# A change to a kernel

A Trainium2 kernel in raw Bass. Each change is traced through the code before it is run; then its result is given, and at the end why.

## The inputs

From the reference program:

~~~python
kernel_name = 'mk_xattn_ffn_d2_seqx_r8_3fcbf3'
~~~

The reference program's inputs, by name, type and shape:

~~~text
x: float32 [8, 128, 512]
ctx_4096: float32 [8, 128, 512]
mask_BxSxS2_bk0: bool [8, 128, 128]
L0_xattn_position_bias: float32 [32, 128, 128]
L0_xattn_ln_weight: float32 [512]
L0_xattn_w_q: float32 [4096, 512]
L0_xattn_w_k: float32 [4096, 512]
L0_xattn_w_v: float32 [4096, 512]
L0_xattn_w_out: float32 [512, 4096]
L0_ffn_weight: float32 [512, 512]
L1_xattn_Wq: float32 [512, 512]
L1_xattn_Wk: float32 [512, 128]
L1_xattn_Wv: float32 [512, 128]
L1_xattn_Wo: float32 [512, 512]
L1_ffn_lora_A: float32 [8, 16, 512]
L1_ffn_lora_B: float32 [8, 512, 16]
L1_ffn_W: float32 [512, 512]
L1_ffn_bias: float32 [512]
L1_ffn_lora_weights: float32 [8]
~~~

## The kernel

This version passes the check below. Parts that the changes do not touch are left out, as marked.

~~~python
from contextlib import ExitStack
import concourse.bass as bass
from concourse import mybir
F32 = mybir.dt.float32
F32R = mybir.dt.float32r
BF16 = mybir.dt.bfloat16
F16 = mybir.dt.float16
U8 = mybir.dt.uint8
U32 = mybir.dt.uint32
ALU = mybir.AluOpType
ACT = mybir.ActivationFunctionType
AX_X = mybir.AxisListType.X
P = 128
B = 8
TOK = B * P
D = 512
DC = D // P
H0 = 32
GH = 2
G = H0 // GH
PAIRS = B // 2
U = 2 * GH
UC = U * P
STEPS = G * PAIRS
PER_LOOP = 2 * PAIRS
LOOPS = STEPS // PER_LOOP
HALF = TOK // 2
WCOLS = DC * GH * P
EPS = 1e-5
NEG = 1e30
QMAX = 127.0
ROUND = 1.5 * 2.0 ** 23
H1, HD1, KVH = 32, 16, 8
HPC = P // HD1
SCALE1 = float(HD1) ** -0.5
LORA_SCALE = 2.0
TINY = 1e-30
def wait(eng, sem, count):
    if isinstance(count, int) and count <= 0:
        return
    eng.wait_ge(sem, count)
def build_program(nc, x, ctxT, w0, pos_bias, mask, lnw, ffn_w, wq1, wkv1, wo1, lora_a,
                  lora_b, lora_w, w1T, bias1, out):
    with ExitStack() as whole:
        def sem(name):
            return whole.enter_context(nc.semaphore(name))
        def psum(name):
            return whole.enter_context(nc.psum_tensor(name, [P, UC], F32))
        def sb(name, shape, dt, stack=whole):
            return stack.enter_context(nc.sbuf_tensor(name, shape, dt))
        banks = [psum(f"bank{i}") for i in range(8)]
        pQ, pK, pV, pS, pT, pA = banks[:6]
        pY = banks[6:]
        ident = sb("ident", [P, P], F32)
        identb = sb("identb", [P, P], BF16)
        y = sb("y", [P, B, D], F32)
        cT = [sb(f"cT_{n}", [P, DC, TOK], F32R) for n in ("hi", "lo")]
        craw = sb("craw", [P, 2, DC, HALF], F32)
        wscale = sb("wscale", [P, DC], F32)
        winv = sb("winv", [P, DC], F32)
        mhalf = sb("mhalf", [P, B], F32)
        loraw = sb("loraw", [P, 1], F32)
        st1 = [sb(f"st1_{i}", [P, 2, 6], F32) for i in range(3)]
        mv1 = [sb(f"mv1_{i}", [P, 2, 2], F32) for i in range(3)]
        ve1 = [sb(f"ve1_{i}", [P, 2], F32) for i in range(3)]
        rs1 = [sb(f"rs1_{i}", [P, 2], F32) for i in range(3)]
        amax = sb("amax", [P, 2], F32)
        ascale = sb("ascale", [P, 2], F32)
        ainv = sb("ainv", [P, 2], F32)
        wv0 = [sb(f"wv0_{n}", [P, DC, GH * P], F32R) for n in ("hi", "lo")]
        def bank_of(b):
            return banks[3 + b % 3]
        l0 = ExitStack()
        def s0(name, shape, dt):
            return sb(name, shape, dt, l0)
        wv = [wv0, [s0(f"wv1_{n}", [P, DC, GH * P], F32R) for n in ("hi", "lo")]]
        xT = [s0(f"xT_{n}", [P, DC, TOK], F32R) for n in ("hi", "lo")]
        wq = [s0(f"wq_{n}", [P, GH, DC, P], F32R) for n in ("hi", "lo")]
        wk = [s0(f"wk_{n}", [P, GH, DC, P], F32R) for n in ("hi", "lo")]
        wo = [[s0(f"wo{i}_{n}", [P, GH, D], F32R) for n in ("hi", "lo")] for i in range(2)]
        raw = {m: s0(f"raw_{m}", [P, WCOLS], F32) for m in "qkvo"}
        qT = s0("qT", [P, GH, TOK], F32)
        kT = s0("kT", [P, GH, TOK], F32)
        V = s0("V", [P, B, GH * P], F32)
        pb = [s0(f"pb{i}", [P, GH, P], F32) for i in range(2)]
        mb = s0("mb", [P, B, P], F32)
        seen = s0("seen", [P, B], F32)
        comb = s0("comb", [P, 2, GH, P], F32)
        S = s0("S", [P, 2, GH, P], F32)
        Pr = s0("Pr", [P, U, P], F32)
        PT = s0("PT", [P, UC], F32)
        aT = [s0(f"aT_{n}", [P, U, P], F32R) for n in ("hi", "lo")]
        nmax = s0("nmax", [P, U], F32)
        ssum = s0("ssum", [P, U], F32)
        rsum = s0("rsum", [P, U], F32)
        def tiles4(flat):
            return flat.rearrange("p (b n) -> p b n", b=4)
        hx = [tiles4(qT[:, :, :].rearrange("p h n -> p (h n)")), tiles4(craw[:, 0].rearrange("p c n -> p (c n)"))]
        xn = [tiles4(V[:, :, :].rearrange("p b n -> p (b n)")), tiles4(craw[:, 1].rearrange("p c n -> p (c n)"))]
        mask8 = s0("mask8", [P, B, P], U8)
        lnwb = Pr[:, :, :].rearrange("p u n -> p (u n)")
        st6 = s0("st6", [P, B, 6], F32)
        mv = s0("mv", [P, B, 2], F32)
        ve = s0("ve", [P, B], F32)
        rs = s0("rs", [P, B], F32)
        rve = s0("rve", [P, B], F32)
        vn = s0("vn", [P, B], F32)
        mse = s0("mse", [P, B], F32)
        r2 = s0("r2", [P, B], F32)
        w_in = {m: sem(f"w_in_{m}") for m in "qkvo"}
        pb_in = [sem(f"pb_in{i}") for i in range(2)]
        c_in = [sem(f"c_in{i}") for i in range(4)]
        x_in = [sem(f"x_in{i}") for i in range(4)]
        mask_in, lnw_in = sem("mask_in"), sem("lnw_in")
        split = {m: sem(f"split_{m}") for m in "qkvo"}
        w_hi = sem("w_hi")
        hi0, c_hi, c_split = sem("hi0"), sem("c_hi"), sem("c_split")
        half_set, ident0, ident_done = sem("half_set"), sem("ident0"), sem("ident_done")
        mb_done, stat_done, aggr_done, ve_done = sem("mb_done"), sem("stat_done"), sem("aggr_done"), sem("ve_done")
        rs_done, h_done, rve_done, mse_done = sem("rs_done"), sem("h_done"), sem("rve_done"), sem("mse_done")
        r2_done, xn_done, xt_done = sem("r2_done"), sem("xn_done"), sem("xt_done")
        xhi_done, x_split, y_init = sem("xhi_done"), sem("x_split"), sem("y_init")
        q_done, k_done, v_done = sem("q_done"), sem("k_done"), sem("v_done")
        q_out, k_out, v_out = sem("q_out"), sem("k_out"), sem("v_out")
        comb_done, sc_done, biased, maxed = sem("comb_done"), sem("sc_done"), sem("biased"), sem("maxed")
        exp_done, recip_done, rsum_done, normed = sem("exp_done"), sem("recip_done"), sem("rsum_done"), sem("normed")
        t_done, pt_out, pv_done = sem("t_done"), sem("pt_out"), sem("pv_done")
        ahi_done, a_split, o_done, y_added = sem("ahi_done"), sem("a_split"), sem("o_done"), sem("y_added")
        stored = sem("stored")
        l0.close()
        k1T = [sb(f"k1T_{n}", [P, TOK], F32R) for n in ("hi", "lo")]
        ones = sb("ones", [P, P], F32)
        wsdiag = sb("wsdiag", [P, DC * P], F32)
        wq1s = [sb(f"l1_wq_{n}", [P, DC, D], F32R) for n in ("hi", "lo")]
        hA = sb("hA", [P, 2, D], F32)
        hB = sb("hB", [P, 2, D], F32)
        xq = sb("xq", [P, 2, D], BF16)
        xqT = sb("xqT", [P, 2, DC, P], BF16)
# ... lines 139 to 156 left out
        rsum1 = sb("rsum1", [P, H1], F32)
        kbd = [c[:, :, :].rearrange("p a n -> p (a n)").rearrange("p (s g k) -> p s g k", s=4, g=KVH) for c in cT]
        small_raw = craw[:, 0].rearrange("p c n -> p (c n)")
        wkv_raw, la, lb = small_raw[:, 0:2 * D], small_raw[:, 2 * D:3 * D], small_raw[:, 3 * D:4 * D]
        big_raw = craw[:, 1]
        wkv1s = wv[0]
        M, PTB, OB, SC = banks[0:2], banks[2:4], banks[4:6], banks[6:8]
# ... lines 164 to 182 left out
        MISC = ("ffn_w", "v_transpose", "lora", "ffn_transpose", "ffn_product", "transpose", "q_product", "o_transpose", "wo_product", "w1_product")
        UNITS = 2 * DC
        ALL_UNITS = UNITS * B
        early = [("stats", 0, 0), ("quant", 0), ("ffn_w", 0), ("ffn_w", 1), ("ffn_w", 2), ("ffn_w", 3),
                 ("ffn_transpose", 0), ("ffn_product", 0), ("ffn_product", 1), ("v_transpose", 0), ("v_transpose", 1)]
        early += [("stats", 0, 1), ("norm2", 0)]
        plan = [("transpose", 0, 2), ("transpose", 1, 2), ("lora", 0), ("lora", 1), ("q_product", 0, 0),
                ("q_product", 0, 1), ("scores", 0), ("scores", 1), ("exps", 0)]
# ... lines 191 to 197 left out
        for b in range(B):
            for i, item in enumerate([("o_norm", b), ("o_transpose", b), ("wo_product", b), ("stats", b, 2),
                                      ("norm3", b), ("transpose", b, 3), ("w1_product", b)]):
                beside[UNITS * (b + 1) + i] += [item]
        for p in range(1, PAIRS):
            for i, item in ((0, ("stats", p, 0)), (1, ("quant", p)), (3, ("ffn_transpose", p)),
                            (4, ("ffn_product", 2 * p)), (4, ("ffn_product", 2 * p + 1)), (7, ("stats", p, 1)),
                            (8, ("norm2", p)), (9, ("transpose", 2 * p, 2)), (9, ("transpose", 2 * p + 1, 2)),
                            (11, ("q_product", p, 0)), (13, ("q_product", p, 1))):
# ... lines 207 to 218 left out
        all_tasks = early + plan
        stats_order = [item for item in all_tasks if item[0] == "stats"]
        for item in all_tasks:
            if item[0] in MISC:
                misc_at[item] = len(misc_at)
        def left(item):
            k = misc_at[item]
            return m_out[k % 2], k // 2 + 1
        def copied_by_dve(n):
            return n % 4 == 3
        block = whole.enter_context(nc.Block())
        def stat_cols(item):
            return slice(item[1] % 2, item[1] % 2 + 1) if item[2] == 2 else slice(0, 2)
        def is_last(it):
            return isinstance(it, int) and it == LOOPS - 1
        def steps(eng, step):
            for u in range(PER_LOOP):
                step(0, u)
            with eng.Fori(1, LOOPS - 1) as it:
                for u in range(PER_LOOP):
                    step(it, u)
            for u in range(PER_LOOP):
                step(LOOPS - 1, u)
        def qk_task(u):
            s = u % PAIRS
            return s % 2, (1 if s < 2 else 0)
        def c_part(i):
            return slice(2 * (i % 2), 2 * (i % 2) + 2), slice(i // 2 * HALF, (i // 2 + 1) * HALF)
        @block.sync
        def _(sp):
            def load(m, g, count):
                wait(sp, split[m], count)
                src = w0[bass.ds(g * 4 + "qkvo".index(m), 1)].rearrange("a p n -> p (a n)")
                sp.dma_start(raw[m][:, :], src).then_inc(w_in[m], 16)
            def load_x(i):
                sp.dma_start(y[:, 2 * i:2 * i + 2, :], x[2 * i:2 * i + 2].rearrange("b p d -> p b d")).then_inc(x_in[i], 16)
            def load_c(i):
                chunks = slice(2 * (i % 2), 2 * (i % 2) + 2)
                sp.dma_start(craw[:, i // 2, chunks], ctxT[:, i // 2, chunks]).then_inc(c_in[i], 16)
            load_x(0)
            load_x(1)
# ... lines 260 to 279 left out
            sp.dma_start(big_raw, ffn_w).then_inc(ffn_in, 16)
            def group(it, par):
                g = it * 2 + par
                if not is_last(it):
                    load("v", g + 2, g + 2)
                if not (is_last(it) and par == 1):
                    load("q", g + 1, 2 * (g + 1))
                    load("k", g + 1, 2 * (g + 1))
                    load("o", g + 1, g + 1)
                    wait(sp, comb_done, PAIRS * g)
                    sp.dma_start(pb[1 - par][:, :, :],
                                 pos_bias[bass.ds(g + 1, 1)].rearrange("a p h k -> p (a h) k"))\
                        .then_inc(pb_in[1 - par], 16)
            for par in range(2):
                group(0, par)
            with sp.Fori(1, LOOPS - 1) as it:
                for par in range(2):
                    group(it, par)
            for par in range(2):
                group(LOOPS - 1, par)
            for w, names, landed in ((wq1, "qk", wq1_in), (wo1, "vo", wo1_in)):
                for i, m in enumerate(names):
                    sp.wait_ge(split[m], 2 * G if w is wq1 else G)
                    sp.dma_start(raw[m][:, :].rearrange("p (c n) -> p c n", c=2), w[:, 2 * i:2 * i + 2]).then_inc(landed, 16)
            sp.wait_ge(*left(("ffn_w", DC - 1)))
            sp.dma_start(big_raw, w1T).then_inc(w1_in, 16)
            sp.wait_ge(q_done, STEPS)
            sp.wait_ge(k_done, STEPS)
            sp.dma_start(biasb[:, :], bias1.partition_broadcast(P)).then_inc(bias_in, 16)
            sp.wait_ge(k1_split, 2)
# ... lines 310 to 326 left out
        def _(pool):
            pool.memset(ident[:, :], 0.0).then_inc(ident0, 1)
            pool.memset(mhalf[:, :], -0.5).then_inc(half_set, 1)
            pool.wait_ge(ident0, 1)
            pool.affine_select(out=ident[:, :], in_=ident[:, :], compare_op=ALU.not_equal, fill=1.0,
                               base=0, pattern=[[-1, P]], channel_multiplier=1).then_inc(ident_done, 1)
            pool.wait_ge(half_set, 1)
            pool.wait_ge(ident_done, 1)
            pool.tensor_copy(identb[:, :], ident[:, :]).then_inc(ident_done, 1)
            def powers(half):
                tiles = slice(4 * half, 4 * half + 4)
                pool.wait_ge(ve_done, half + 1)
                pool.tensor_tensor(rs[:, tiles], ve[:, tiles], mhalf[:, tiles], ALU.pow).then_inc(rs_done, 1)
                pool.wait_ge(mse_done, half + 1)
                pool.tensor_tensor(r2[:, tiles], mse[:, tiles], mhalf[:, tiles], ALU.pow).then_inc(r2_done, 1)
            def start_y(tiles):
                for b in tiles:
                    pool.wait_ge(h_done, b + 1)
                    pool.tensor_tensor(y[:, b, :], y[:, b, :], hx[b // 4][:, b % 4, :], ALU.add).then_inc(y_init, 1)
            powers(0)
            start_y((0, 1))
            powers(1)
            start_y(range(2, B))
            pool.wait_ge(mb_done, 2)
            def step(it, u):
                t, par, s = it * PER_LOOP + u, u // PAIRS, u % PAIRS
                if s == 0:
                    wait(pool, pb_in[par], 16 * (it + 1))
                wait(pool, biased, t)
                pool.tensor_tensor(comb[:, :, :, :],
                                   pb[par][:, :, :].unsqueeze(1).to_broadcast([P, 2, GH, P]),
                                   mb[:, 2 * s:2 * s + 2, :].unsqueeze(2).to_broadcast([P, 2, GH, P]),
                                   ALU.add).then_inc(comb_done, 1)
            steps(pool, step)
            pool.wait_ge(q_done, STEPS)
            pool.memset(ones[:, :], 1.0).then_inc(pchain, 1)
            pool.wait_ge(wmax_done, 1)
            for c in range(DC):
                pool.tensor_tensor(wsdiag[:, c * P:(c + 1) * P], ident[:, :], wscale[:, c:c + 1].to_broadcast([P, P]),
                                   ALU.mult).then_inc(diag_done, 1)
            n = 0
            for item in all_tasks:
                kind = item[0]
                if item == ("ffn_product", 0):
                    pool.wait_ge(kv_done, 4)
                    for c in cT:
                        pool.memset(c[:, :, :].bitcast(F32), 0.0).then_inc(pchain, 1)
                    pool.wait_ge(pchain, 3)
                    pool.sem_inc(zeroed, 1)
                if kind == "stats":
                    n += 1
                    cols = stat_cols(item)
                    pool.wait_ge(ve1_done, n)
                    pool.tensor_tensor(rs1[item[2]][:, cols], ve1[item[2]][:, cols], mhalf[:, cols], ALU.pow)\
                        .then_inc(rs1_done, 1)
                elif kind == "ffn_product":
# ... lines 383 to 391 left out
        def _(act):
            def copy(dst, src, done):
                act.activation(dst, src, ACT.Copy).then_inc(done, 1)
            def evac_qk(done, n, bank, dst, h, half, said):
                wait(act, done, n)
                copy(dst[:, h, half * HALF:(half + 1) * HALF], bank[:, :], said)
            def evac_v(n, s):
                wait(act, v_done, n)
                copy(V[:, 2 * s:2 * s + 2, :], pV[:, :].rearrange("p (b n) -> p b n", b=2), v_out)
            def hi_c(i):
                act.wait_ge(c_in[i], 16)
                chunks, cols = c_part(i)
                copy(cT[0][:, chunks, cols], craw[:, i // 2, chunks], c_hi)
            def hi_x(b):
                act.wait_ge(xt_done, b + 1)
                copy(xT[0][:, :, b * P:(b + 1) * P], bank_of(b)[:, :].rearrange("p (c n) -> p c n", c=DC), xhi_done)
            act.wait_ge(w_in["k"], 16)
            copy(flat4(wk[0]), raw["k"][:, :], hi0)
            hi_c(0)
            hi_c(1)
            act.wait_ge(w_in["v"], 16)
            copy(flat3(wv[0][0]), raw["v"][:, :], hi0)
            for b in range(4):
                hi_x(b)
            act.wait_ge(w_in["q"], 16)
            copy(flat4(wq[0]), raw["q"][:, :], hi0)
            evac_qk(k_done, 1, pK, kT, 0, 0, k_out)
            evac_qk(k_done, 2, pK, kT, 1, 0, k_out)
            hi_c(2)
            hi_c(3)
            act.wait_ge(xt_done, 4)
            evac_v(1, 0)
            evac_v(2, 1)
            act.wait_ge(y_init, 4)
            evac_qk(q_done, 1, pQ, qT, 0, 0, q_out)
            evac_qk(q_done, 2, pQ, qT, 1, 0, q_out)
            for b in range(4, B):
                hi_x(b)
            evac_v(3, 2)
            evac_v(4, 3)
            act.wait_ge(w_in["v"], 32)
            copy(flat3(wv[1][0]), raw["v"][:, :], hi0)
            act.wait_ge(w_in["o"], 16)
            copy(flat3(wo[0][0]), raw["o"][:, :], hi0)
            def task(item):
                kind = item[0]
                n = item[1] if len(item) > 1 else 0
                if kind in MISC:
                    k = misc_at[item]
                    m = M[k % 2]
                if kind in ("transpose", "o_transpose"):
                    dst = oT if kind == "o_transpose" else x3T
                    w = slice(0, P)
                    if kind == "transpose" and item[2] == 2:
                        dst, w = x2T, slice((n % 2) * P, (n % 2 + 1) * P)
                    act.wait_ge(m_done, k + 1)
                    copy(dst[0][:, :, w], m[:, :].rearrange("p (c n) -> p c n", c=DC), m_hi)
                elif kind == "q_product":
                    act.wait_ge(m_done, k + 1)
                    c = 2 * item[2]
                    act.activation(q1T[n % 2][0][:, c:c + 2, :], m[:, :].rearrange("p (c n) -> p c n", c=2), ACT.Copy,
                                   scale=SCALE1).then_inc(m_hi, 1)
                elif kind == "ffn_w":
                    act.wait_ge(m_done, k + 1)
                    copy(ffnT[:, n, :], m[:, :], m_out[k % 2])
                elif kind == "v_transpose":
                    act.wait_ge(m_done, k + 1)
                    copy(v1[:, 4 * n:4 * n + 4, :], m[:, :].rearrange("p (b n) -> p b n", b=4), m_out[k % 2])
                elif kind == "wq_split":
                    act.wait_ge(wq1_in, 32)
                    act.wait_ge(q_done, STEPS)
                    copy(wq1s[0][:, 2 * n:2 * n + 2, :], raw["qk"[n]][:, :].rearrange("p (c n) -> p c n", c=2), wq1_hi)
                elif kind == "wo_split":
                    act.wait_ge(wo1_in, 32)
                    act.wait_ge(o_done, STEPS)
                    copy(wo1s[0][:, 2 * n:2 * n + 2, :], raw["vo"[n]][:, :].rearrange("p (c n) -> p c n", c=2), wo1_hi)
                elif kind == "w1_split":
                    act.wait_ge(w1_merged, n + 1)
                    copy(w1s[0][:, n, :], big_raw[:, n, :], w1_hi)
                elif kind == "exps":
                    act.wait_ge(max1_done, n + 1)
                    wait(act, t1_done, n - 1)
                    if n % UNITS == 0:
                        wait(act, o1_done, n // UNITS - 1)
                    for i in range(U):
                        j = n % UNITS * U + i
                        act.activation(Pr1[:, n % 2, i, :], SC[n % 2][:, i * P:(i + 1) * P], ACT.Exp,
                                       bias=nm1[:, n % 2, i:i + 1], accum_out=sum1[:, n // UNITS % 2, j:j + 1])\
                            .then_inc(exp1_done, 1)
                elif kind == "probs_t" and not copied_by_dve(n):
                    act.wait_ge(t1_done, n + 1)
                    wait(act, pv1_done, n - 1)
                    copy(PT1[:, n % 2, :], PTB[n % 2][:, :], pt1_out[n % 2])
            def step(it, u):
                t, s = it * PER_LOOP + u, u % PAIRS
                wait(act, maxed, t + 1)
                for i in range(U):
                    act.activation(Pr[:, i, :], S[:, i // GH, i % GH, :], ACT.Exp, bias=nmax[:, i:i + 1],
                                   accum_out=ssum[:, i:i + 1]).then_inc(exp_done, 1)
                h, half = qk_task(u)
                if not (is_last(it) and u >= PER_LOOP - 2):
                    evac_qk(q_done, t + 3, pQ, qT, h, half, q_out)
                    evac_qk(k_done, t + 3, pK, kT, h, half, k_out)
                elif s == 2:
                    for i in range(2):
                        act.wait_ge(kv_done, i + 3)
                        copy(v1T[:, i * HALF:(i + 1) * HALF], banks[i][:, :], v1_out)
                else:
                    task(("ffn_w", 2))
                    task(("ffn_w", 3))
                if is_last(it) and u == PAIRS:
                    act.wait_ge(small_in, 48)
                    act.wait_ge(v_done, STEPS)
# ... lines 505 to 509 left out
                copy(aT[0][:, :, :], pA[:, :].rearrange("p (u n) -> p u n", u=U), ahi_done)
                if not (is_last(it) and u >= PAIRS):
                    evac_v(t + 5, s)
                elif s < 2:
                    act.wait_ge(kv_done, s + 1)
                    copy(k1T[0][:, s * HALF:(s + 1) * HALF], pV[:, :], k1_hi)
                elif s == 2:
                    task(("ffn_w", 0))
# ... lines 518 to 529 left out
        def _(pe):
            TERMS = [(0, 0), (0, 1), (1, 0)]
            def project(bank, w, acts, h, half, done):
                n = 0
                for a, b in TERMS:
                    for c in range(DC):
                        mm = pe.matmul(bank[:, :], w[a][:, h, c, :], acts[b][:, c, half * HALF:(half + 1) * HALF],
                                       start=(n == 0), stop=(n == 3 * DC - 1))
                        n += 1
                mm.then_inc(done, 1)
            def project_kv(bank, cols, half):
                n = 0
                for a, b in TERMS:
                    for c in range(DC):
                        mm = pe.matmul(bank[:, :], wkv1s[a][:, c, cols], cT[b][:, c, half * HALF:(half + 1) * HALF],
                                       start=(n == 0), stop=(n == 3 * DC - 1))
                        n += 1
                mm.then_inc(kv_done, 1)
            def v_part(par, s, todo):
                for n in todo:
                    i, k = divmod(n, 3 * DC)
                    (a, w), c = TERMS[k // DC], k % DC
                    b = 2 * s + i
                    mm = pe.matmul(pV[:, i * GH * P:(i + 1) * GH * P], cT[a][:, c, b * P:(b + 1) * P],
                                   wv[par][w][:, c, :], start=(k == 0), stop=(k == 3 * DC - 1))
                return mm
            def transpose_x(half):
                for i in range(4):
                    b = 4 * half + i
                    pe.wait_ge(xn_done, b + 1)
                    wait(pe, x_split, b - 2)
                    for c in range(DC):
                        mm = pe.transpose(bank_of(b)[:, c * P:(c + 1) * P], xn[half][:, i, c * P:(c + 1) * P], ident[:, :])
                    mm.then_inc(xt_done, 1)
            def first_v(s):
                wait(pe, v_out, s)
                v_part(0, s, range(6 * DC)).then_inc(v_done, 1)
            pe.wait_ge(ident_done, 1)
            transpose_x(0)
            pe.wait_ge(split["k"], 2)
            pe.wait_ge(c_split, 2)
            project(pK, wk, cT, 0, 0, k_done)
            pe.wait_ge(k_out, 1)
            project(pK, wk, cT, 1, 0, k_done)
            pe.wait_ge(split["v"], 1)
            first_v(0)
            pe.wait_ge(split["q"], 2)
            pe.wait_ge(x_split, 4)
            project(pQ, wq, xT, 0, 0, q_done)
            first_v(1)
            pe.wait_ge(q_out, 1)
            project(pQ, wq, xT, 1, 0, q_done)
            transpose_x(1)
            pe.wait_ge(c_split, 4)
            first_v(2)
            first_v(3)
            def task(item):
                kind = item[0]
                n = item[1] if len(item) > 1 else 0
                if kind in MISC:
                    k = misc_at[item]
                    m = M[k % 2]
                    if k < 2:
                        pe.wait_ge(v1_out, k + 1)
                    wait(pe, m_out[k % 2], k // 2)
                if kind == "ffn_transpose":
                    pe.wait_ge(xq_done, n + 1)
                    for i in range(2):
                        for c in range(DC):
                            j = i * DC + c
                            mm = pe.transpose(m[:, :].bitcast(BF16)[:, j * P:(j + 1) * P], xq[:, i, c * P:(c + 1) * P], identb[:, :])
                    mm.then_inc(m_done, 1)
                elif kind == "ffn_product":
                    if n == 0:
                        pe.wait_ge(*left(("ffn_w", DC - 1)))
                    pe.wait_ge(*left(("ffn_transpose", n // 2)))
# ... lines 606 to 678 left out
                    if kind == "wo_product":
                        src, w1, before = oT, wo1s, ("o_transpose", n)
                        pe.wait_ge(wo1_split, 2)
                    else:
                        src, w1, before = x3T, w1s, ("transpose", n, 3)
                        pe.wait_ge(w1_split, DC)
                    pe.wait_ge(*left(before))
                    j = 0
                    for a, w in TERMS:
                        for c in range(DC):
                            mm = pe.matmul(m[:, :], src[a][:, c, :], w1[w][:, c, :], start=(j == 0), stop=(j == 3 * DC - 1))
                            j += 1
                    mm.then_inc(m_done, 1)
            def step(it, u):
                t, par, s = it * PER_LOOP + u, u // PAIRS, u % PAIRS
                g = it * 2 + par
                last = is_last(it)
                n = min(t + 2, STEPS) if isinstance(t, int) else t + 2
                wait(pe, q_out, n)
                wait(pe, k_out, n)
                wait(pe, biased, t)
                if isinstance(it, int) and t == 0:
                    pe.wait_ge(x_split, B)
                for i in range(U):
                    b, h = 2 * s + i // GH, i % GH
                    mm = pe.matmul(pS[:, i * P:(i + 1) * P], qT[:, h, b * P:(b + 1) * P],
                                   kT[:, h, b * P:(b + 1) * P], start=True, stop=True)
                mm.then_inc(sc_done, 1)
                if not (last and u >= PER_LOOP - 2):
                    h, half = qk_task(u)
                    if s >= 2:
                        wait(pe, split["q"], 2 * (g + 1) + h + 1)
                        wait(pe, split["k"], 2 * (g + 1) + h + 1)
                    project(pQ, wq, xT, h, half, q_done)
                    project(pK, wk, cT, h, half, k_done)
                elif s == 2:
                    pe.wait_ge(q_out, STEPS)
                    pe.wait_ge(k_out, STEPS)
                    for i in range(2):
                        project_kv(banks[i], slice(P, 2 * P), i)
                else:
                    for c in (2, 3):
                        task(("ffn_w", c))
                    task(("ffn_transpose", 0))
                wait(pe, normed, t + 1)
                for i in range(U):
                    mm = pe.transpose(pT[:, i * P:(i + 1) * P], Pr[:, i, :], ident[:, :])
                mm.then_inc(t_done, 1)
                has_v = not (last and par == 1)
                if has_v:
                    if s == 0:
                        wait(pe, split["v"], g + 2)
                    wait(pe, v_out, t + 4)
                    v_part(1 - par, s, range(8))
# ... lines 733 to 762 left out
                if s == 0:
                    wait(pe, split["o"], g + 1)
                wait(pe, a_split, t + 1)
                wait(pe, y_added, 2 * t)
                for i in range(2):
                    n = 0
                    for a, w in TERMS:
                        for h in range(GH):
                            mm = pe.matmul(pY[i][:, :], aT[a][:, i * GH + h, :], wo[par][w][:, h, :],
                                           start=(n == 0), stop=(n == 3 * GH - 1))
                            n += 1
# ... lines 774 to 778 left out
        def _(dve):
            def sub_hi(dst, src, hi, done, n=1):
                dve.tensor_tensor(dst, src, hi.bitcast(F32), ALU.subtract).then_inc(done, n)
            def lo_c(i):
                dve.wait_ge(c_hi, i + 1)
                chunks, cols = c_part(i)
                sub_hi(cT[1][:, chunks, cols], craw[:, i // 2, chunks], cT[0][:, chunks, cols], c_split)
            def stats(half):
                for b in range(4 * half, 4 * half + 4):
                    if b % 2 == 0:
                        dve.wait_ge(x_in[b // 2], 16)
                    dve.bn_stats(st6[:, b, :], y[:, b, :]).then_inc(stat_done, 1)
                for b in range(4 * half, 4 * half + 4):
                    dve.wait_ge(stat_done, b + 1)
                    dve.bn_aggr(mv[:, b, :], st6[:, b, :]).then_inc(aggr_done, 1)
                tiles = slice(4 * half, 4 * half + 4)
                dve.wait_ge(aggr_done, 4 * half + 4)
                dve.tensor_scalar(ve[:, tiles], mv[:, tiles, 1], EPS, None, ALU.add).then_inc(ve_done, 1)
                dve.wait_ge(ve_done, half + 1)
                dve.reciprocal(rve[:, tiles], ve[:, tiles]).then_inc(rve_done, 1)
                dve.wait_ge(rve_done, 2 * half + 1)
                dve.tensor_tensor(vn[:, tiles], mv[:, tiles, 1], rve[:, tiles], ALU.mult).then_inc(rve_done, 1)
                dve.wait_ge(rve_done, 2 * half + 2)
                dve.tensor_scalar(mse[:, tiles], vn[:, tiles], EPS, None, ALU.add).then_inc(mse_done, 1)
            def layernorm(half):
                dve.wait_ge(rs_done, half + 1)
                for b in range(4 * half, 4 * half + 4):
                    dve.tensor_scalar(hx[half][:, b % 4, :], y[:, b, :], mv[:, b, 0:1], rs[:, b:b + 1],
                                      ALU.subtract, ALU.mult).then_inc(h_done, 1)
            def rmsnorm(half):
                dve.wait_ge(r2_done, half + 1)
                dve.wait_ge(lnw_in, 16)
                for b in range(4 * half, 4 * half + 4):
                    dve.wait_ge(h_done, b + 1)
                    dve.scalar_tensor_tensor(xn[half][:, b % 4, :], hx[half][:, b % 4, :], r2[:, b:b + 1], lnwb,
                                             ALU.mult, ALU.mult).then_inc(xn_done, 1)
            def lo_x(half):
                for b in range(4 * half, 4 * half + 4):
                    dve.wait_ge(xhi_done, b + 1)
                    sub_hi(xT[1][:, :, b * P:(b + 1) * P], bank_of(b)[:, :].rearrange("p (c n) -> p c n", c=DC),
                           xT[0][:, :, b * P:(b + 1) * P], x_split)
            stats(0)
            dve.wait_ge(hi0, 1)
            sub_hi(flat4(wk[1]), raw["k"][:, :], flat4(wk[0]), split["k"], 2)
            layernorm(0)
            rmsnorm(0)
            lo_c(0)
            lo_c(1)
            stats(1)
            dve.wait_ge(hi0, 2)
            sub_hi(flat3(wv[0][1]), raw["v"][:, :], flat3(wv[0][0]), split["v"])
            lo_x(0)
            dve.wait_ge(c_split, 2)
            layernorm(1)
            dve.wait_ge(hi0, 3)
            sub_hi(flat4(wq[1]), raw["q"][:, :], flat4(wq[0]), split["q"], 2)
            lo_c(2)
            lo_c(3)
            dve.wait_ge(c_split, 4)
            rmsnorm(1)
            dve.wait_ge(mask_in, 16)
            dve.tensor_reduce(seen[:, :], mask8[:, :, :], AX_X, ALU.max).then_inc(mb_done, 1)
            dve.tensor_scalar(mb[:, :, :], mask8[:, :, :], NEG, -NEG, ALU.mult, ALU.add).then_inc(mb_done, 1)
            lo_x(1)
            def split_more():
                dve.wait_ge(hi0, 4)
                sub_hi(flat3(wv[1][1]), raw["v"][:, :], flat3(wv[1][0]), split["v"])
                dve.wait_ge(hi0, 5)
                sub_hi(flat3(wo[0][1]), raw["o"][:, :], flat3(wo[0][0]), split["o"])
            def round_ffn():
                dve.wait_ge(ffn_in, 16)
                dve.tensor_reduce(winv[:, :], big_raw, AX_X, ALU.max, apply_absolute_value=True).then_inc(wq_chain, 1)
                dve.wait_ge(wq_chain, 1)
                dve.tensor_scalar(wscale[:, :], winv[:, :], 1.0 / QMAX, TINY, ALU.mult, ALU.max).then_inc(wmax_done, 1)
                dve.wait_ge(wmax_done, 1)
                dve.reciprocal(winv[:, :], wscale[:, :]).then_inc(wq_chain, 1)
                dve.wait_ge(wq_chain, 2)
                for c in range(DC):
                    dve.tensor_scalar(big_raw[:, c, :], big_raw[:, c, :], winv[:, c:c + 1], ROUND, ALU.mult, ALU.add)\
                        .then_inc(wq_chain, 1)
                dve.wait_ge(wq_chain, 2 + DC)
                dve.tensor_scalar(big_raw, big_raw, ROUND, None, ALU.subtract).then_inc(wmax_done, 1)
            def add_y(o_count, s, i):
                wait(dve, o_done, o_count)
                b = 2 * s + i
                dve.tensor_tensor(y[:, b, :], pY[i][:, :], y[:, b, :], ALU.add).then_inc(y_added, 1)
            links = [0]
            def link(ins):
                links[0] += 1
                ins.then_inc(chain, 1)
                dve.wait_ge(chain, links[0])
            his = [0]
            def quant_end(p):
                for i in range(2):
                    dve.tensor_scalar(hA[:, i, :], hA[:, i, :], ainv[:, i:i + 1], ROUND, ALU.mult, ALU.add)\
                        .then_inc(chain, 1)
                links[0] += 2
                dve.wait_ge(chain, links[0])
                dve.tensor_scalar(xq[:, :, :], hA[:, :, :], ROUND, None, ALU.subtract).then_inc(xq_done, 1)
            def task(item):
                kind = item[0]
                n = item[1] if len(item) > 1 else 0
                if kind in MISC:
                    k = misc_at[item]
                    m = M[k % 2]
                if kind == "stats":
                    w = item[2]
                    tiles = (n,) if w == 2 else (2 * n, 2 * n + 1)
# ... lines 887 to 899 left out
                    dve.wait_ge(chain, links[0])
                    cols = stat_cols(item)
                    dve.tensor_scalar(ve1[w][:, cols], mv1[w][:, cols, 1], EPS, None, ALU.add).then_inc(ve1_done, 1)
                elif kind in ("quant", "norm2", "norm3"):
                    w = ("quant", "norm2", "norm3").index(kind)
                    before = {"quant": ("stats", n, 0), "norm2": ("stats", n, 1), "norm3": ("stats", n, 2)}[kind]
                    dve.wait_ge(rs1_done, 1 + stats_order.index(before))
                    for b in ((n,) if w == 2 else (2 * n, 2 * n + 1)):
                        h = (hA[:, b % 2, :], hB[:, b % 2, :], hC[:, :])[w]
                        dve.tensor_scalar(h, y[:, b, :], mv1[w][:, b % 2, 0:1], rs1[w][:, b % 2:b % 2 + 1],
                                          ALU.subtract, ALU.mult).then_inc((chain, hB_done, hC_done)[w], 1)
                    if kind == "quant":
                        links[0] += 2
# ... lines 913 to 936 left out
                elif kind == "w1_split":
                    dve.wait_ge(w1_hi, n + 1)
                    dve.wait_ge(wo1_split, 2)
                    sub_hi(w1s[1][:, n, :], big_raw[:, n, :], w1s[0][:, n, :], w1_split)
                elif kind in ("wq_split", "wo_split"):
                    w, r, hi, done = ((wq1s, "qk", wq1_hi, wq1_split) if kind == "wq_split" else
                                      (wo1s, "vo", wo1_hi, wo1_split))
                    dve.wait_ge(hi, n + 1)
                    sub_hi(w[1][:, 2 * n:2 * n + 2, :], raw[r[n]][:, :].rearrange("p (c n) -> p c n", c=2),
                           w[0][:, 2 * n:2 * n + 2, :], done)
                elif kind in ("transpose", "o_transpose"):
                    his[0] += 1
                    dst = oT if kind == "o_transpose" else x3T
                    w = slice(0, P)
                    if kind == "transpose" and item[2] == 2:
                        dst, w = x2T, slice((n % 2) * P, (n % 2 + 1) * P)
                    dve.wait_ge(m_hi, his[0])
                    sub_hi(dst[1][:, :, w], m[:, :].rearrange("p (c n) -> p c n", c=DC), dst[0][:, :, w], m_out[k % 2])
                elif kind == "q_product":
                    his[0] += 1
# ... lines 957 to 959 left out
                    dve.scalar_tensor_tensor(q[1][:, c:c + 2, :], m[:, :].rearrange("p (c n) -> p c n", c=2), SCALE1,
                                             q[0][:, c:c + 2, :].bitcast(F32), ALU.mult, ALU.subtract).then_inc(m_out[k % 2], 1)
                elif kind == "scores":
                    dve.wait_ge(s1_done, n + 1)
# ... lines 964 to 980 left out
                elif kind == "w1_product":
# ... lines 982 to 985 left out
                    dve.sem_inc(m_out[k % 2], 1)
            def step(it, u):
                t, par, s = it * PER_LOOP + u, u // PAIRS, u % PAIRS
                g = it * 2 + par
# ... lines 990 to 1003 left out
                if last and par == 1 and s == 2:
                    dve.wait_ge(q_done, STEPS)
                    dve.wait_ge(k_done, STEPS)
                    task(("quant", 0))
                if last and par == 1 and s == 3:
# ... lines 1009 to 1027 left out
                def split_whole(m, dst, count, hi_count):
                    wait(dve, w_in[m], 16 * count)
                    dve.tensor_copy(flat3(dst[0]), raw[m][:, :]).then_inc(w_hi, 1)
                    wait(dve, w_hi, hi_count)
                    sub_hi(flat3(dst[1]), raw[m][:, :], flat3(dst[0]), split[m])
# ... lines 1033 to 1035 left out
                if s in (1, 2) and not (last and par == 1):
                    h = s - 1
                    wait(dve, q_done, t + 2)
                    wait(dve, k_done, t + 2)
                    for m, w in (("q", wq), ("k", wk)):
                        wait(dve, w_in[m], 16 * (g + 2))
                        dve.tensor_copy(w[0][:, h].rearrange("p c n -> p (c n)"),
                                        raw[m][:, h * D:(h + 1) * D]).then_inc(w_hi, 1)
                    base = (6 * g if not last else 6 * g - 1) + (1 if h == 0 else 3)
                    for j, (m, w) in enumerate((("q", wq), ("k", wk))):
# ... lines 1046 to 1073 left out
def flat3(w):
    return w[:, :, :].rearrange("p a n -> p (a n)")
def flat4(w):
    return w[:, :, :, :].rearrange("p a b n -> p (a b n)")
def kernel(**inputs):
# ... lines 1079 to 1082 left out
    def by_head(w):
        return w.reshape(G, GH, P, DC, P).transpose(0, 4, 1, 3, 2).reshape(G, P, WCOLS)
    wv = a["L0_xattn_w_v"].reshape(G, GH * P, DC, P).transpose(0, 3, 2, 1).reshape(G, P, WCOLS)
    wo = a["L0_xattn_w_out"].reshape(D, G, GH, P).transpose(1, 3, 2, 0).reshape(G, P, WCOLS)
    def rows(w):
        return w.reshape(DC, P, -1).transpose(1, 0, 2)
# ... lines 1089 to 1108 left out
    for name, v in arrays.items():
        v = np.ascontiguousarray(v)
        sent[f"in_{name}"] = v
        aps.append(nc.dram_tensor(f"in_{name}", v.shape, mybir.dt.from_np(v.dtype), kind="ExternalInput").ap())
    aps.append(nc.dram_tensor("out_x", (B, P, D), F32, kind="ExternalOutput").ap())
# ... lines 1114 to 1117 left out
~~~

## The check

Each version is built for the chip and then run in the instruction-level simulator with its race detector on. The run must end, and the outputs must be finite and agree with the reference within bounds. A version can fail by a data race, a semaphore race, a deadlock, NaN or inf, wrong values, a read of memory that it has not written, or a refusal by the build. The simulator fills memory that was never written with NaN and refuses most reads of bytes that still belong to an earlier tile. The race detector takes semaphore waits and drains, with what follows from them, as order. Queue order serves between TensorE's matmuls and transposes, except in the row-tile case below; on another engine it does not order a compute instruction's write after an earlier compute instruction's read, whatever the distance. It also counts as data races, when nothing orders them, two engines on one PSUM bank and 32-partition quadrant, reads included; two matmuls from different row tiles of one tiling mode into one bank and quadrant; and two Pool instructions in which different Q7 cores both read or both write the same 16 partitions, the cores being counted from each operand's start partition. A wait on an engine's compute instruction covers its earlier compute instructions. Most reads of SBUF or PSUM bytes last written under another tensor's name are refused, padding included.

## Change 1, to the kernel above

~~~diff
--- before.py
+++ after.py
@@ -69,7 +69,7 @@
         ainv = sb("ainv", [P, 2], F32)
         wv0 = [sb(f"wv0_{n}", [P, DC, GH * P], F32R) for n in ("hi", "lo")]
         def bank_of(b):
-            return banks[3 + b % 3]
+            return banks[3 + b % 4]
         l0 = ExitStack()
         def s0(name, shape, dt):
             return sb(name, shape, dt, l0)
@@ -114,7 +114,7 @@
         mask_in, lnw_in = sem("mask_in"), sem("lnw_in")
         split = {m: sem(f"split_{m}") for m in "qkvo"}
         w_hi = sem("w_hi")
-        hi0, c_hi, c_split = sem("hi0"), sem("c_hi"), sem("c_split")
+        hi0, c_hi, c_split, c_split1 = sem("hi0"), sem("c_hi"), sem("c_split"), sem("c_split1")
         half_set, ident0, ident_done = sem("half_set"), sem("ident0"), sem("ident_done")
         mb_done, stat_done, aggr_done, ve_done = sem("mb_done"), sem("stat_done"), sem("aggr_done"), sem("ve_done")
         rs_done, h_done, rve_done, mse_done = sem("rs_done"), sem("h_done"), sem("rve_done"), sem("mse_done")
@@ -345,6 +345,11 @@
                     pool.tensor_tensor(y[:, b, :], y[:, b, :], hx[b // 4][:, b % 4, :], ALU.add).then_inc(y_init, 1)
             powers(0)
             start_y((0, 1))
+            for i in (2, 3):
+                pool.wait_ge(c_hi, i + 1)
+                chunks, cols = c_part(i)
+                pool.tensor_tensor(cT[1][:, chunks, cols], craw[:, i // 2, chunks], cT[0][:, chunks, cols].bitcast(F32),
+                                   ALU.subtract).then_inc(c_split1, 1)
             powers(1)
             start_y(range(2, B))
             pool.wait_ge(mb_done, 2)
@@ -415,10 +420,10 @@
                 hi_x(b)
             act.wait_ge(w_in["q"], 16)
             copy(flat4(wq[0]), raw["q"][:, :], hi0)
-            evac_qk(k_done, 1, pK, kT, 0, 0, k_out)
-            evac_qk(k_done, 2, pK, kT, 1, 0, k_out)
             hi_c(2)
             hi_c(3)
+            evac_qk(k_done, 1, pK, kT, 0, 0, k_out)
+            evac_qk(k_done, 2, pY[1], kT, 1, 0, k_out)
             act.wait_ge(xt_done, 4)
             evac_v(1, 0)
             evac_v(2, 1)
@@ -557,7 +562,7 @@
                 for i in range(4):
                     b = 4 * half + i
                     pe.wait_ge(xn_done, b + 1)
-                    wait(pe, x_split, b - 2)
+                    wait(pe, x_split, b - 3)
                     for c in range(DC):
                         mm = pe.transpose(bank_of(b)[:, c * P:(c + 1) * P], xn[half][:, i, c * P:(c + 1) * P], ident[:, :])
                     mm.then_inc(xt_done, 1)
@@ -566,11 +571,15 @@
                 v_part(0, s, range(6 * DC)).then_inc(v_done, 1)
             pe.wait_ge(ident_done, 1)
             transpose_x(0)
-            pe.wait_ge(split["k"], 2)
-            pe.wait_ge(c_split, 2)
-            project(pK, wk, cT, 0, 0, k_done)
-            pe.wait_ge(k_out, 1)
-            project(pK, wk, cT, 1, 0, k_done)
+            n = 0
+            for (a, b), ready in (((0, 0), ((hi0, 1), (c_hi, 2))), ((1, 0), ((split["k"], 2),)), ((0, 1), ((c_split, 2),))):
+                for r in ready:
+                    pe.wait_ge(*r)
+                for c in range(DC):
+                    mm = pe.matmul(pK[:, :], wk[a][:, 0, c, :], cT[b][:, c, 0:HALF], start=(n == 0), stop=(n == 3 * DC - 1))
+                    n += 1
+            mm.then_inc(k_done, 1)
+            project(pY[1], wk, cT, 1, 0, k_done)
             pe.wait_ge(split["v"], 1)
             first_v(0)
             pe.wait_ge(split["q"], 2)
@@ -579,9 +588,9 @@
             first_v(1)
             pe.wait_ge(q_out, 1)
             project(pQ, wq, xT, 1, 0, q_done)
+            pe.wait_ge(c_split1, 2)
+            first_v(2)
             transpose_x(1)
-            pe.wait_ge(c_split, 4)
-            first_v(2)
             first_v(3)
             def task(item):
                 kind = item[0]
@@ -697,13 +706,13 @@
                 wait(pe, q_out, n)
                 wait(pe, k_out, n)
                 wait(pe, biased, t)
-                if isinstance(it, int) and t == 0:
-                    pe.wait_ge(x_split, B)
                 for i in range(U):
                     b, h = 2 * s + i // GH, i % GH
                     mm = pe.matmul(pS[:, i * P:(i + 1) * P], qT[:, h, b * P:(b + 1) * P],
                                    kT[:, h, b * P:(b + 1) * P], start=True, stop=True)
                 mm.then_inc(sc_done, 1)
+                if isinstance(it, int) and t == 0:
+                    pe.wait_ge(x_split, B)
                 if not (last and u >= PER_LOOP - 2):
                     h, half = qk_task(u)
                     if s >= 2:
@@ -824,17 +833,15 @@
             rmsnorm(0)
             lo_c(0)
             lo_c(1)
-            stats(1)
             dve.wait_ge(hi0, 2)
             sub_hi(flat3(wv[0][1]), raw["v"][:, :], flat3(wv[0][0]), split["v"])
             lo_x(0)
+            dve.wait_ge(hi0, 3)
+            sub_hi(flat4(wq[1]), raw["q"][:, :], flat4(wq[0]), split["q"], 2)
+            stats(1)
             dve.wait_ge(c_split, 2)
             layernorm(1)
-            dve.wait_ge(hi0, 3)
-            sub_hi(flat4(wq[1]), raw["q"][:, :], flat4(wq[0]), split["q"], 2)
-            lo_c(2)
-            lo_c(3)
-            dve.wait_ge(c_split, 4)
+            dve.wait_ge(c_split1, 2)
             rmsnorm(1)
             dve.wait_ge(mask_in, 16)
             dve.tensor_reduce(seen[:, :], mask8[:, :, :], AX_X, ALU.max).then_inc(mb_done, 1)
~~~

### Trace

1. The diff, in order.
   - `bank_of` goes from `3 + b % 3` to `3 + b % 4`: tiles 0..7 use banks 3,4,5,6,3,4,5,6.
   - A new semaphore `c_split1`.
   - Pool computes `cT[1]` parts 2 and 3 from `craw[:, 1]` and increments `c_split1`.
   - Act moves `hi_c(2)` and `hi_c(3)` ahead of the two K evacuations; the second K evacuation reads `pY[1]` (bank 7).
   - `transpose_x` waits `b - 3` instead of `b - 2`.
   - PE opens the first K group term by term; the second K group goes to `pY[1]`, and the `k_out` 1 wait goes.
   - `first_v(2)` moves before `transpose_x(1)`, gated by `c_split1` 2.
   - In the PE step, `x_split >= B` moves from before the scores to after them.
   - DVE: `stats(1)` and the wq split are reordered, `lo_c(2)` and `lo_c(3)` are removed, and `rmsnorm(1)` waits on `c_split1`.

2. Does the four-bank rotation with `wait(pe, x_split, b - 3)` protect reuse? Tile 3 (bank 6) needs nothing. Tile 4 writes bank 3 and waits for 1, which is `lo_x` of tile 0. Tile 5 waits for 2, tile 6 for 3, tile 7 for 4. Each is the previous holder of that bank, and `lo_x` waits `xhi_done`, so Act's read is covered too. Bank 6 is `pY[0]` and bank 7 is `pY[1]`; tiles never use bank 7, so the second K group does not meet them.

3. The Pool subtraction. Its inputs are `craw[:, 1]` and `cT[0]`, both in SBUF, two tensors of equal `[P, 2, HALF]` shape; the output is SBUF F32R, as DVE produced before. The elementwise operation is one GPSIMD supports. `pool.wait_ge(c_hi, 3)` and then 4 cover Act's `hi_c(2)` and `hi_c(3)`, which themselves wait for `c_in`. The two Pool instructions cover different chunks, and every Q7 core stays on its own partitions. `c_part(2)` gives chunks 0:2, columns HALF:TOK; `c_part(3)` gives chunks 2:4, same columns. No byte is missed.

4. Does DVE overwrite `craw` too soon? `layernorm(1)` writes `hx[1]`, which is `craw[:, 0]`; parts 0 and 1 were consumed by `lo_c(0)` and `lo_c(1)`, and `c_split` 2 is waited for. `rmsnorm(1)` writes `xn[1]`, which is `craw[:, 1]`; `dve.wait_ge(c_split1, 2)` follows both Pool reads, and Pool's `c_hi` waits carry Act's reads. Closed.

5. The first K group. Term (0,0) reads `wk[0]` and `cT[0]` parts 0 and 1: `hi0` 1 and `c_hi` 2. Term (1,0) reads `wk[1]`: `split["k"]` 2, posted in one increment. Term (0,1) reads `cT[1]`: `c_split` 2. The start flag is set for n = 0 only, and the last matmul has n = 11 = 3·DC − 1. The second group writes bank 7 and the evacuation waits `k_done` 2 there. In step 0 `k_out` 2 is waited for before `pK` is rewritten, and `pY[1]` is next written after later waits. Sound.

6. Could the new order deadlock? Act reaches `act.wait_ge(y_init, 4)` before the Q evacuation. Pool gives `y_init` 1 and 2, then needs `c_hi` 4, which Act issued earlier. `powers(1)` needs `stats(1)`. DVE reaches that after `lo_x(0)` (needs `xhi_done` 4, earlier on Act) and `hi0` 3, also earlier on Act. `y_init` 3 and 4 need `h_done` 4 from `layernorm(0)`. `first_v(2)` needs `v_out` 2, from `evac_v(2, 1)`, whose `v_done` 2 comes from `first_v(1)`, before it on PE. `first_v(3)` needs `v_out` 3; Act posts that after `hi_x(4..7)`, and PE has issued those transposes by then. No cycle in these lines.

7. `first_v(2)` reads the second half of `cT`, hi and lo. `c_split1` 2 implies both Pool writes and, through `c_hi` 4, both Act writes. `v_out` 2 frees `pV`. `wv[0]` was ready at `split["v"]` 1. Sound; `first_v(3)` inherits the same order.

8. The moved `x_split >= B`. The scores of t = 0 write `pS`, which is `banks[3]`. Under the new map bank 3 last held tile 4: `bank_of(4) = banks[3]`. Its readers are Act's `hi_x(4)` and DVE's `sub_hi(xT[1]..., bank_of(b)...)` in `lo_x(1)`, whose increment takes `x_split` to 5. Is PE behind that DVE read when it issues the scores?
   - `wait(pe, q_out, 2)` and `wait(pe, k_out, 2)`: Act evacuations placed before `hi_x(4)`, so they say nothing about `lo_x(4)`.
   - `wait(pe, biased, t)` with t = 0 returns at once.
   - `transpose_x(1)` waits at most `x_split` 4, for tile 7, and `xn_done` 8. DVE posts `xn_done` 8 in `rmsnorm(1)`, ahead of the mask reduction, the mask `tensor_scalar` and `lo_x(1)`; it covers only earlier DVE work.
   - `first_v(3)` waits `v_out` 3. Act posts it after `hi_x(7)`, so Act's read of bank 3 is ordered. Those Act lines wait on `xt_done` and `v_done`, never on DVE's `x_split`.
   - `c_split1` is Pool's and comes earlier still.
   The value needed is 5, and the most PE has seen is 4.

9. Concretely, at t = 0 the four score matmuls write columns 0..511 of bank 3 on all 128 partitions, while `lo_x(4)` may still be reading the same bank through all four chunks. The wait for 8 stands only after `mm.then_inc(sc_done, 1)`. This is a write against an unordered read by another engine, and also two engines on one bank and quadrant; the Trainium skill's PSUM page says the hardware does not arbitrate such accesses and they must be guarded by semaphore.

10. Remaining users. `pT` (bank 4), `pA` (bank 5) and `pY[0]` (bank 6) are written after the moved wait, so tiles 5, 6 and 7 are safe. DVE's part of the step is partly left out, but it follows `lo_x(1)` on DVE and cannot delay PE's first scores, which no DVE step semaphore gates. Trips t ≥ 1 follow the wait of t = 0.

11. Weighing: the Pool split, `craw` aliases, K bank and queue orders close. Step 8 leaves tile 4's low-part read and the first score write with no ordering path, independent of timing. The race detector, which takes only waits as order, should report it in the first step. Wrong values would need an actual overwrite, and the race comes ahead of that. The forecast is a data race on bank 3.

Verdict before the run: it fails with a data race (chance of passing: 4 in 100).

### Result

The version failed with a data race.

~~~text
PsumBankConflict: PSUM bank conflict (core 0): PE WRITE(bank3) and the earlier DVE READ(bank3) both use PSUM bank 3, partitions 0-31, and nothing orders them: the earlier instruction is DVE instruction #52 and engine PE is only synchronized with DVE instructions through #49.
Prior Instruction I-5586 : DVE TensorTensor wait:S[xhi_done]>=5 out=[dt.float32r@xT_lo_set+512:[[4096, 128], [1024, 4], [1, 128]]] in=[dt.float32@bank3_set:[[512, 128], [1, 512]], dt.float32@xT_hi_set+512:[[4096, 128], [1024, 4], [1, 128]]] op=AluOpType.subtract  update:S[x_split]++1
Current Instruction I-1802 :  PE Matmult wait:S[k_out]>=2 out=[dt.float32@bank3_set:[[512, 128], [1, 128]]] in=[dt.float32@kT_set:[[2048, 128], [1, 128]], dt.float32@qT_set:[[2048, 128], [1, 128]]] start_tensor_calc=True stop_tensor_calc=True tile_size=(128, 128) tile_position=(0, 0) 
~~~

## Trying a fix

Step 8 found this fault: PE's I-1802 is the first score write of bank 3, and DVE's I-5586 is `lo_x` of tile 4, with `xhi_done` 5. DVE #52 lies beyond the #49 known to PE. The scores need `x_split` 5; the projections keep 8.

~~~diff
--- before.py
+++ after.py
@@ -707,4 +707,6 @@
                 wait(pe, k_out, n)
                 wait(pe, biased, t)
+                if isinstance(it, int) and t == 0:
+                    pe.wait_ge(x_split, 5)
                 for i in range(U):
                     b, h = 2 * s + i // GH, i % GH
~~~

The wait puts the first score write after tile 4's DVE read and, through `xhi_done`, Act's read. Increments 6 to 8 follow the counted ones on DVE, and `lo_x(1)` needs nothing from the scores, so neither a semaphore race nor a deadlock follows. Tiles 5 to 7 stay behind the wait for 8. The remaining risk is a fault in left-out lines that the first one hid. Chance of passing: 90 in 100.

The patched version passed the check.

The run confirms that a wait for 5 before the scores of t = 0 clears the report and that no second fault was hidden behind it; the patched version was not run on a chip. The patch cures the fault. It gives up only the part of the moved wait that let those scores run ahead of tile 4's low part. Moving the wait for `B` back above the scores would also order them, but would undo that line of the change.

## Why change 1 failed

The deciding rule, in the stated check and the Trainium skill's PSUM page, is that two engines on one bank and quadrant need an order. Before the change, bank 3 last held tile 6, and the wait for `B` stood before the scores. A chip could be harmed too: the PSUM page reports an error and wrong data for a reader that overlaps a TensorE write. Whether the two would overlap in time on a chip is not shown.

The trace in hindsight. Step 8 decided it, and step 9 named the right kind of failure. Step 11 is too narrow where it says that the race detector takes only waits as order: it also takes drains and, except in the row-tile case, the queue order between TensorE's matmuls and transposes, but neither orders this DVE read before the PE write. Step 10 touches left-out DVE step lines, but its point holds on printed ones, because `wait(pe, biased, t)` is empty at t = 0. The patched version settles, for the simulator, the doubts closed in steps 2 to 7: the Pool subtraction, the `craw` reuse, the K group in `pY[1]` and the queue order. Step 10's claim that banks 4 to 6 stay safe behind the wait for 8 also holds in the patched version.

To carry over. When a bank rotation changes or a wait is moved past a PSUM write, recompute which tile last held that bank, and check that waits, direct or through another engine, order the first new write after that tile's last read on every other engine.
